# A change to a kernel

A Trainium2 kernel in raw Bass. Each change is traced through the code before it is run; then its result is given, and at the end why.

## The inputs

The reference program's inputs, by name, type and shape:

~~~text
x: float32 [1250, 512]
src: int32 [21250]
dst: int32 [21250]
edge_attr_64: float32 [21250, 64]
edge_type_32: int32 [21250]
edge_weight1: float32 [21250, 1]
L0_gnn_bases: float32 [8, 512, 512]
L0_gnn_w_comp: float32 [32, 8]
L0_gnn_h_bias: float32 [512]
L1_gnn_W1: float32 [1088, 512]
L1_gnn_b1: float32 [512]
L1_gnn_W2: float32 [512, 512]
L1_gnn_b2: float32 [512]
L1_gnn_W3: float32 [1024, 512]
L1_gnn_b3: float32 [512]
L1_gnn_W4: float32 [512, 512]
L1_gnn_b4: float32 [512]
L1_gnn_gamma: float32 [512]
L1_gnn_beta: float32 [512]
~~~

## The kernel

This version passes the check below. Parts that the changes do not touch are left out, as marked.

~~~python
from contextlib import ExitStack
import concourse.bass as bass
from concourse import mybir
F32 = mybir.dt.float32
F32R = mybir.dt.float32r
I32 = mybir.dt.int32
ALU = mybir.AluOpType
ACT = mybir.ActivationFunctionType
AX_X = mybir.AxisListType.X
P = 128
N = 1250
E = 21250
D = 512
KC = D // P
ED = 64
R = 32
NB = 8
NP = 125
NT = N // NP
NP_CUTS = (slice(0, 112), slice(112, NP))
TG = 4
GROUPS = -(-E // (P * TG * 2)) * 2
T = GROUPS * TG
# ... lines 24 to 26 left out
WN = 16
WINDOWS = -(-N // WN)
NPAD = N + WN
BR = ED
ROWS = 8
BANKS = 8
QT = P // R
TQ = T // QT
# ... lines 35 to 46 stand in the diff
def carrier(eng, turns):
    return lambda: eng.sem_inc(turns, 1)
def gnn_kernel(nc, x, src_t, dst_t, dst_e, etype, norm_t, edge_attr, bases, w_comp, h_bias, w1, b1,
               w2, b2, w3, b3, w4, b4, gamma, beta, out):
    h0_rows = nc.dram_tensor("h0_rows", [N, D], F32, kind="Internal").ap()
    xa_rows = nc.dram_tensor("xa_rows", [N, D], F32, kind="Internal").ap()
    xb_parts = nc.dram_tensor("xb_parts", [NPAD, 2, D], F32, kind="Internal").ap()
    by_tile = "(t p) f -> p t f"
    x_v = x.rearrange(by_tile, p=NP)
    out_v = out.rearrange(by_tile, p=NP)
    h0_v = h0_rows.rearrange(by_tile, p=NP)
    xa_v = xa_rows.rearrange(by_tile, p=NP)
    xb_v = xb_parts[0:N, :, :].rearrange("(t p) h f -> p t h f", p=NP)
    with ExitStack() as whole:
        def sbuf(stack, name, shape, dt=F32):
            return stack.enter_context(nc.sbuf_tensor(name, shape, dt))
        def psum(stack, name, shape):
            return stack.enter_context(nc.psum_tensor(name, shape, F32))
        def sem(stack, name):
            return stack.enter_context(nc.semaphore(name))
        src_idx = sbuf(whole, "src_idx", [P, T], I32)
        dst_idx = sbuf(whole, "dst_idx", [P, T], I32)
        dst_row = sbuf(whole, "dst_row", [P, T], I32)
        dst_rel = sbuf(whole, "dst_rel", [P, T + ROWS])
        wide = sbuf(whole, "wide", [1, 1], I32)
        win_node = sbuf(whole, "win_node", [P, T])
        iota = sbuf(whole, "iota", [P, WN])
        ident = sbuf(whole, "ident", [P, P])
        x1 = sbuf(whole, "x1", [NP, NT, D])
        layer0 = whole.enter_context(ExitStack())
        coef = sbuf(layer0, "coef", [P, T + ROWS, NB])
        with ExitStack() as st:
# ... lines 79 to 83 left out
            with ExitStack() as types:
# ... lines 85 to 88 left out
        with ExitStack() as st:
            G = sbuf(st, "G", [P, KC, NB, NPAD])
            with ExitStack() as st2:
                layer0_stages(nc, st2, sbuf, psum, sem, G, first_parts, x1, src_idx, dst_idx, dst_row,
                              dst_rel, win_node, coef, iota, ident, wide, src_t, dst_t, norm_t, etype,
                              w_comp, x_v, h0_v, h0_rows, bases, h_bias)
# ... lines 95 to 101 stand in the diff
                w2_lo = sbuf(edge_st, "w2_lo", [P, KC, D], F32R)
                wc_hi = sbuf(edge_st, "wc_hi", [P, D], F32R)
# ... lines 104 to 118 stand in the diff
    ROUNDS = 2
    TR = NT // ROUNDS
    W = TR * NP
    pieces = NB * KC
    with ExitStack() as scatter:
        rows = sbuf(scatter, "rows", [P, ROWS, D])
# ... lines 125 to 155 left out
    mv = temp(at, NT * 2, NP).rearrange("p (t k) -> p t k", k=2)
# ... lines 157 to 168 left out
    ps = psum(st, "l0_ps", [P, BANKS, 512])
# ... lines 170 to 195 left out
    rows_in = [sem(st, f"rows_in{i}") for i in range(ROWS)]
# ... lines 197 to 236 left out
    def products(eng, q, bank):
        for c in range(KC):
            mm = eng.matmul(ps[:, bank, c * NB * WN:(c + 1) * NB * WN],
# ... lines 240 to 251 left out
    with nc.Block() as block:
        @block.sync
        def _(eng):
# ... lines 255 to 277 left out
        def _(eng):
# ... lines 279 to 415 left out
        def _(eng):
# ... lines 417 to 441 left out
            def coefs(k):
# ... lines 443 to 448 left out
                own = coef[:, g0 * QT:g1 * QT, :]
# ... lines 450 to 533 left out
            general = eng.value_load(wide[0:1, 0:1], min_val=0, max_val=1)
            with eng.If(general == 0):
                starts = [eng.alloc_register(f"l0_start{k}") for k in range(TG)]
                eng.sem_inc(added, BANKS)
                def turns(i0, i1, build=True):
                    with eng.Fori(i0, i1, 1) as i:
                        for half in range(2):
                            t0 = ROWS * i + half * TG
# ... lines 542 to 580 left out
            def low_parts(g):
                s = g % 2
                eng.wait_ge(hi_at, 2 * g + 1)
                eng.tensor_tensor(wb_lo[:, s, :], wb[:, s, :], wb_hi[:, s, :].bitcast(F32),
                                  ALU.subtract).then_inc(lo_at, 1)
                eng.wait_ge(hi_at, 2 * g + 2)
                eng.tensor_tensor(g_lo[:, s, :], g_part(*divmod(g, pieces)), g_hi[:, s, :].bitcast(F32),
                                  ALU.subtract).then_inc(lo_at, 1)
            for r in range(ROUNDS):
# ... lines 590 to 595 left out
                for k in range(TR):
                    own = x1[:, r * TR + k, :]
# ... lines 598 to 614 stand in the diff
    std = sbuf(st, "std1", [NP, NT])
# ... lines 616 to 621 left out
    tp = psum(st, "tp1", [P, 2, D])
    ps = psum(st, "ab_ps", [P, 4, D])
    w1_in = [sem(st, f"w1_in{a}") for a in range(2)]
    b1_in = sem(st, "b1_in")
    edge_in = sem(st, "edge_in")
    edge_hi = sem(st, "edge_hi")
# ... lines 628 to 631 left out
    h_at = sem(st, "h1_at")
# ... lines 633 to 639 stand in the diff
    ab_at = sem(st, "ab_at")
# ... lines 641 to 644 left out
    by_chunk = "p (c n) -> p c n"
    with nc.Block() as block:
        @block.sync
        def _(eng):
            for a in range(2):
                eng.dma_start(w1ab[:, a * KC:(a + 1) * KC, :],
                              w1[a * D:(a + 1) * D, :].rearrange("(c p) n -> p c n", p=P))\
                    .then_inc(w1_in[a], 16)
# ... lines 653 to 663 stand in the diff
                eng.wait_ge(ab_at, 2 * t + 1)
                for own in NP_CUTS:
                    eng.dma_start(xa_v[own, t, :], rows_a[own, t % 2, :]).then_inc(ab_out[t % 2], 16)
                eng.wait_ge(parts_at, 2 * t + 2)
                for own in NP_CUTS:
                    eng.dma_start(xb_v[own, t, :, :], parts_b[own, t % 2, :, :].bitcast(F32))\
# ... lines 670 to 674 left out
        def _(eng):
            def h_part(t):
                eng.tensor_scalar(h1[:, t, :], x1[:, t, :], mv[:, t, 0:1], rstd[:, t:t + 1],
                                  ALU.subtract, ALU.mult).then_inc(norm_at, 1)
                eng.wait_ge(norm_at, 2 + t)
# ... lines 680 to 689 stand in the diff
                if t >= 2:
                    eng.wait_ge(ab_out[t % 2], 64 * (t // 2))
                eng.tensor_copy(rows_a[:, t % 2, :], ps[0:NP, 2 * (t % 2), :]).then_inc(ab_at, 1)
                wait(eng, parts_at, 2 * (t - 1))
                eng.tensor_tensor(rows_b[:, t % 2, :], ps[0:NP, 2 * (t % 2) + 1, :], b1b[:, :],
                                  ALU.add).then_inc(ab_at, 1)
                eng.wait_ge(parts_at, 2 * t + 1)
                eng.tensor_tensor(parts_b[:, t % 2, 1, :], rows_b[:, t % 2, :],
                                  parts_b[:, t % 2, 0, :].bitcast(F32), ALU.subtract)\
                    .then_inc(parts_at, 1)
            eng.memset(eps[:, :], EPS).then_inc(eps_at, 1)
            for t in range(NT):
                eng.bn_stats(stats[:, t, :], x1[:, t, :]).then_inc(stat, 1)
            for t in range(NT):
                eng.wait_ge(stat, t + 1)
                eng.bn_aggr(mv[:, t, :], stats[:, t, :]).then_inc(stat, 1)
# ... lines 706 to 710 left out
            for n in range(CH):
                eng.wait_ge(w1_hi_at, n + 1)
                eng.tensor_tensor(w1_lo[:, n, :], w1ab[:, n, :], w1_hi[:, n, :].bitcast(F32),
                                  ALU.subtract).then_inc(w1_lo_at, 1)
# ... lines 715 to 722 left out
            for t in range(NT):
# ... lines 724 to 726 left out
                    ht_low(t + 1)
# ... lines 728 to 742 stand in the diff
                eng.wait_ge(ab_at, 2 * t + 2)
                if t >= 2:
                    eng.wait_ge(ab_out[t % 2], 64 * (t // 2))
                eng.activation(parts_b[:, t % 2, 0, :], rows_b[:, t % 2, :], ACT.Copy)\
                    .then_inc(parts_at, 1)
            for n in range(CH):
                if n % KC == 0:
                    eng.wait_ge(w1_in[n // KC], 16)
                eng.activation(w1_hi[:, n, :], w1ab[:, n, :], ACT.Copy).then_inc(w1_hi_at, 1)
                if n == KC - 1:
                    eng.wait_ge(stat, 2 * NT)
                    eng.wait_ge(eps_at, 1)
                    eng.activation(std[:, :], mv[:, :, 1:2].squeeze(2), ACT.Sqrt, bias=eps[:, :])\
                        .then_inc(std_at, 1)
# ... lines 757 to 778 stand in the diff
                mm.then_inc(tp_done, 1)
            transposes(0)
# ... lines 781 to 787 stand in the diff
                    for c in range(KC):
                        n = a * KC + c
                        if t == 0:
# ... lines 791 to 810 stand in the diff
    dst_b = sbuf(st, "dst_b", [P, 2, TG * P], I32)
    one = sbuf(st, "one", [P, 2, TG, WN])
    idx_b = sbuf(st, "idx_b", [P, 1], I32)
    pz1 = psum(st, "pz1", [P, 2, D])
    pt = psum(st, "pt", [P, 2, D])
    pz2 = psum(st, "pz2", [P, 2, D])
    pg = psum(st, "pg", [P, 2, D])
# ... lines 818 to 846 left out
    g_one = sem(st, "g_one")
# ... lines 848 to 856 stand in the diff
        return 2 * TG * i + TG * d + k
    def count(i, d, per=16):
        return per * i + per * (d // 2 + 1)
    def steps(eng, step, first, last):
        lo, hi = 3, GROUPS - 4
        hi -= (hi - lo + 1) % 2
        for j in range(first, lo):
            step(0, j, j)
        with eng.Fori(0, (hi - lo + 1) // 2, 1) as i:
            for p in range(2):
                step(i, lo + p, None)
        for j in range(hi + 1, last + 1):
            step(0, j, j)
    def there(j, d):
        return j is None or 0 <= j + d < GROUPS
    def pe_program(eng, general):
        carry = carrier(eng, pe_turns)
        def edge_products(i, d, k):
# ... lines 875 to 879 left out
            wait(eng, z1_at, tile(i, d, k) - 1)
# ... lines 881 to 883 left out
            rows = ED if general else BR + 2 * WN
            eng.matmul(pz1[:, k % 2, :], ea_n[0:rows, s, k * P:(k + 1) * P], wx[0:rows, k, :],
                       start=False, stop=True).then_inc(z1_mm, 1)
        def transposes(i, d, k):
# ... lines 888 to 890 left out
            for c in range(KC):
                mm = eng.transpose(pt[:, k % 2, c * P:(c + 1) * P],
                                   U1[:, d % 2, k * D + c * P:k * D + (c + 1) * P], ident[:, :])
            mm.then_inc(t_mm, 1)
        def hidden_products(i, d, k):
# ... lines 896 to 898 left out
            for c in range(KC):
                for part, w in ((h_hi, w2_hi), (h_hi, w2_lo), (h_lo, w2_hi)):
                    mm = eng.matmul(pz2[:, k % 2, :], part[:, k % 2, c * P:(c + 1) * P], w[:, c, :],
# ... lines 902 to 904 left out
        def window_products(s, k):
            for c in range(KC):
                mm = eng.matmul(pg[:, k % 2, c * WN:(c + 1) * WN], U2[:, s, k * D + c * P:k * D + (c + 1) * P],
# ... lines 908 to 922 left out
        def plain_step(i, d, j):
# ... lines 924 to 931 left out
        def step(i, d, j):
            if there(j, 0):
                hidden_products(i, d, 1)
            if there(j, -2):
                sum_products(i, d - 2, 0)
                sum_products(i, d - 2, 1)
            if there(j, 3):
                edge_products(i, d + 3, 0)
            if there(j, 0):
                hidden_products(i, d, 2)
            if there(j, -2):
                sum_products(i, d - 2, 2)
            if there(j, 1):
                transposes(i, d + 1, 0)
                transposes(i, d + 1, 1)
            if there(j, 3):
                edge_products(i, d + 3, 1)
            if there(j, 0):
                hidden_products(i, d, 3)
            if there(j, -2):
                sum_products(i, d - 2, 3)
            if there(j, 1):
                hidden_products(i, d + 1, 0)
            if there(j, 3):
                edge_products(i, d + 3, 2)
            if there(j, 1):
                transposes(i, d + 1, 2)
            if there(j, 3):
# ... lines 960 to 966 stand in the diff
            eng.wait_ge(z1_at, tile(i, d, TG))
            wait(eng, t_mm, tile(i, d - 1, 0))
            eng.activation(U1[:, d % 2, :], X[:, d % 2, :], ACT.Sigmoid, scale=-1.0).then_inc(sig1, 1)
        def sigmoid_2(i, d):
            eng.wait_ge(z2_at, tile(i, d, TG))
            wait(eng, sum_mm, tile(i, d - 1, 0))
# ... lines 973 to 980 left out
        def hi_part(i, d, k):
            t = tile(i, d, k)
            eng.wait_ge(t_mm, t + 1)
            wait(eng, z2_mm, t - 1)
            eng.activation(h_hi[:, k % 2, :], pt[:, k % 2, :], ACT.Identity).then_inc(hi_at, 1)
        def plain_step(i, d, j):
# ... lines 987 to 995 left out
        def step(i, d, j):
            if there(j, -2):
                arc(U2, i, d - 2, sig2, arc2)
            if there(j, 0):
                hi_part(i, d, 1)
            if there(j, -2):
                sine(U2, i, d - 2, arc2, sin2)
            if there(j, 1):
                arc(U1, i, d + 1, sig1, arc1)
            if there(j, 0):
                hi_part(i, d, 2)
            if there(j, 1):
                sine(U1, i, d + 1, arc1, sin1)
            if there(j, -1):
                sigmoid_2(i, d - 1)
            if there(j, 0):
                hi_part(i, d, 3)
            if there(j, 2):
                sigmoid_1(i, d + 2)
            if there(j, 1):
                hi_part(i, d + 1, 0)
        steps(eng, plain_step if general else step, -2, GROUPS + 1)
    def dve_program(eng, general):
# ... lines 1019 to 1031 left out
        def preactivation(i, d, k):
# ... lines 1033 to 1037 left out
            own = X[:, d % 2, k * D:(k + 1) * D]
# ... lines 1039 to 1054 left out
        def one_hots(i, d):
            wait(eng, sum_mm, tile(i, d - 1, 0))
# ... lines 1057 to 1065 left out
        def sum_up(i, d, k):
# ... lines 1067 to 1073 left out
            else:
                eng.wait_ge(g_at, t * WINDOWS + 1)
                eng.tensor_copy(node[:, :], dst_idx[:, bass.ds(t, 1)]).then_inc(g_node, 1)
                with eng.Fori(0, WINDOWS, 1) as w:
                    n = t * WINDOWS + w
                    eng.wait_ge(g_node, n + t + 1)
                    eng.tensor_scalar(one[:, s, k, :], iota[:, :], node[:, :], None,
                                      ALU.is_equal).then_inc(g_one, 1)
                    eng.wait_ge(g_one, n + 1)
                    eng.tensor_scalar(node[:, :], node[:, :], -float(WN), None, ALU.add)\
                        .then_inc(g_node, 1)
# ... lines 1085 to 1090 stand in the diff
                for k in range(TG):
                    preactivation(i, d, k)
                times(U1, X, i, d, sin1, hid)
# ... lines 1094 to 1099 left out
        def step(i, d, j):
            if there(j, -2):
                eng.reg_load(starts, dst_row[0:1, bass.ds(tile(i, d - 2, 0), TG)])
            if there(j, 0):
                lo_part(i, d, 1)
            if there(j, 2):
                preactivation(i, d + 2, 0)
                preactivation(i, d + 2, 1)
            if there(j, 3):
                window_rows(i, d + 3)
            if there(j, 2):
                preactivation(i, d + 2, 2)
            if there(j, -2):
                times(U2, X2, i, d - 2, sin2, msg)
            if there(j, 2):
                preactivation(i, d + 2, 3)
            if there(j, 0):
                lo_part(i, d, 2)
# ... lines 1118 to 1123 stand in the diff
                lo_part(i, d, 3)
                second_preactivation(i, d, 1)
            if there(j, -2):
                sum_up(i, d - 2, 1)
            if there(j, 0):
                second_preactivation(i, d, 2)
            if there(j, 1):
                lo_part(i, d + 1, 0)
            if there(j, -1):
                one_hots(i, d - 1)
            if there(j, 0):
                second_preactivation(i, d, 3)
            if there(j, -2):
# ... lines 1137 to 1143 stand in the diff
        def rows_of_edges(i, d):
            s = d % 2
            if d >= 2:
                eng.wait_ge(a_in[s], count(i, d - 2, 64))
            wait(eng, hid, grp(i, d) - 1)
            for k in range(TG):
                t = tile(i, d, k)
                eng.indirect_dma_start(X[:, s, k * D:(k + 1) * D], None, xa_rows,
                                       bass.IndirectOffsetOnAxis(ap=src_idx[:, t:t + 1], axis=0))\
                    .then_inc(a_in[s], 16)
            if general:
                add_rows_of_nodes(i, d)
        def add_rows_of_nodes(i, d):
            s = d % 2
            eng.wait_ge(a_in[s], count(i, d, 64))
            for k in range(TG):
                t = tile(i, d, k)
                eng.tensor_copy(idx_b[:, :], dst_row[:, bass.ds(t, 1)]).then_inc(ib_at, 1)
# ... lines 1162 to 1167 left out
                own = X[:, s, k * D:(k + 1) * D]
                for h in range(2):
                    eng.tensor_tensor(own, own, XB[:, h, :], ALU.add).then_inc(xb_at, 1)
                    eng.wait_ge(xb_at, 2 * t + h + 1)
            eng.sem_inc(x_at, 1)
        def left_sides(i, d):
            s = d % 2
            eng.wait_ge(ea_in[s], count(i, d, 48))
            wait(eng, z1_mm, tile(i, d - 1, 0))
# ... lines 1177 to 1179 left out
            eng.tensor_tensor(ea_hl[0:ED, s, :], ea[0:ED, s, :], ea_n[0:ED, s, :].bitcast(F32),
                              ALU.subtract).then_inc(ea_at, 1)
        def step(i, d):
            rows_of_edges(i, d)
            left_sides(i, d + 1)
        rows_of_edges(0, 0)
        left_sides(0, 0)
# ... lines 1187 to 1192 stand in the diff
        with eng.If(general == 0):
            program(eng, 0)
        with eng.Else():
            program(eng, 1)
    with nc.Block() as block:
        @block.sync
        def _(eng):
            starts = [eng.alloc_register(f"wx_start{k}") for k in range(TG)]
            def attributes(i, d):
                s = d % 2
                wait(eng, ea_at, 3 * grp(i, d - 1))
                wait(eng, hot_at, grp(i, d - 1))
# ... lines 1205 to 1210 left out
            def windows(i, d):
                eng.reg_load(starts, dst_row[0:1, bass.ds(tile(i, d, 0), TG)])
                for k in range(TG):
                    wait(eng, z1_mm, tile(i, d - 1, k) + 1)
# ... lines 1215 to 1227 left out
        def _(eng):
            branch(eng, pool_program)
        @block.tensor
        def _(eng):
            branch(eng, pe_program)
        @block.scalar
        def _(eng):
            branch(eng, act_program)
# ... lines 1236 to 1252 stand in the diff
    ut_lo = sbuf(st, "ut_lo", [P, 2, D], F32R)
    stats = sbuf(st, "stats2", [NP, NT, 6])
    mv = sbuf(st, "mv2", [NP, NT, 2])
# ... lines 1256 to 1258 left out
    p3 = psum(st, "p3", [P, 4, D])
    pt = psum(st, "pt3", [P, 2, D])
    p4 = psum(st, "p4", [P, 2, D])
    w3_in = [sem(st, f"w3_in{c}") for c in range(KC)]
    w4_in = sem(st, "w4_in")
    w_hi_at = sem(st, "w34_hi_at")
# ... lines 1265 to 1271 stand in the diff
    s_at = sem(st, "s_at")
    quarter = sbuf(st, "quarter3", [NP, 1])
# ... lines 1274 to 1276 left out
    tp = sem(st, "tp3")
# ... lines 1278 to 1286 left out
    f1 = sem(st, "f1")
    f2 = sem(st, "f2")
    f3 = sem(st, "f3")
    stored = sem(st, "stored")
    def slot(t):
# ... lines 1292 to 1299 stand in the diff
    with nc.Block() as block:
        @block.sync
# ... lines 1302 to 1311 stand in the diff
                    eng.dma_start(out_v[own, t, :], x1[own, t, :]).then_inc(stored, 16)
            eng.wait_ge(stored, 32 * NT)
        @block.tensor
        def _(eng):
            def first(g):
                if g >= 2:
# ... lines 1318 to 1331 stand in the diff
                for t in turns[g]:
                    s, i = slot(t)
                    wait(eng, ut_lo_at, t - 1)
                    for c in range(KC):
                        mm = eng.transpose(pt[:, t % 2, c * P:c * P + NP],
                                           U[:, s, i, c * P:(c + 1) * P], ident[0:NP, 0:NP])
                    mm.then_inc(tp, 1)
                for t in turns[g]:
                    eng.wait_ge(ut_lo_at, t + 1)
                    wait(eng, y_a, t - 1)
                    for c in range(KC):
                        for n, (u, w) in enumerate(((ut_hi, w4_hi), (ut_hi, w4_lo), (ut_lo, w4_hi))):
                            mm = eng.matmul(p4[0:NP, t % 2, :], u[:, t % 2, c * P:c * P + NP],
                                            w[:, c, :], start=(c == 0 and n == 0),
                                            stop=(c == KC - 1 and n == 2))
                    mm.then_inc(mm4, 1)
            first(0)
            for g in range(len(turns)):
                if g + 1 < len(turns):
                    first(g + 1)
                if g == 0:
                    eng.wait_ge(w_lo_at, KC + 1)
# ... lines 1354 to 1360 stand in the diff
            def deviations(t0, t1):
                eng.wait_ge(aggr, t1)
                eng.activation(std[:, t0:t1], mv[:, t0:t1, 1:2].squeeze(2), ACT.Sqrt,
                               bias=eps[:, :]).then_inc(std_at, 1)
            def input_high(t):
# ... lines 1366 to 1383 stand in the diff
                eng.wait_ge(z_at, tiles[-1] + 1)
                if g >= 2:
                    eng.wait_ge(tp, turns[g - 2][-1] + 1)
                eng.activation(tiles_of(U, g), tiles_of(Z, g), ACT.Sigmoid, scale=-1.0)\
# ... lines 1388 to 1396 left out
                for t in tiles:
                    eng.wait_ge(tp, t + 1)
                    wait(eng, mm4, t - 1)
                    eng.activation(ut_hi[:, t % 2, :].rearrange(view, c=KC)[:, :, 0:NP],
                                   pt[:, t % 2, :].rearrange(view, c=KC)[:, :, 0:NP], ACT.Identity)\
# ... lines 1402 to 1405 left out
        @block.gpsimd
        def _(eng):
# ... lines 1408 to 1421 stand in the diff
                for t in turns[g]:
                    eng.wait_ge(mm4, t + 1)
# ... lines 1424 to 1430 stand in the diff
            def aggregate(t0, t1):
                for t in range(t0, t1):
                    eng.wait_ge(stat, t + 1)
                    eng.bn_aggr(mv[:, t, :], stats[:, t, :]).then_inc(aggr, 1)
            def inverse(batch, t0, t1):
                eng.wait_ge(std_at, batch + 1)
                eng.reciprocal(rstd[:, t0:t1], std[:, t0:t1]).then_inc(r_at, 1)
# ... lines 1438 to 1444 stand in the diff
                    eng.scalar_tensor_tensor(x1[:, t, :], h1[:, t, :], rstd[:, t:t + 1], x1[:, t, :],
                                             ALU.mult, ALU.add).then_inc(f3, 1)
            eng.memset(quarter[:, :], HALF_PI).then_inc(eps_at, 1)
# ... lines 1448 to 1460 stand in the diff
                    s, i = slot(t)
# ... lines 1462 to 1468 stand in the diff
                    .then_inc(u_at, 1)
# ... lines 1470 to 1478 left out
                for t in tiles:
                    eng.wait_ge(ut_at, t + 1)
                    eng.tensor_tensor(ut_lo[:, t % 2, :].rearrange(view, c=KC)[:, :, 0:NP],
                                      pt[:, t % 2, :].rearrange(view, c=KC)[:, :, 0:NP],
                                      ut_hi[:, t % 2, :].rearrange(view, c=KC)[:, :, 0:NP]
                                      .bitcast(F32), ALU.subtract).then_inc(ut_lo_at, 1)
# ... lines 1485 to 1519 left out
~~~

## The check

Each version is built for the chip and then run in the instruction-level simulator with its race detector on. The run must end, and the outputs must be finite and agree with the reference within bounds. A version can fail by a data race, a semaphore race, a deadlock, NaN or inf, wrong values, a read of memory that it has not written, or a refusal by the build. The simulator fills memory that was never written with NaN and refuses most reads of bytes that still belong to an earlier tile.

## Change 1, to the kernel above

~~~diff
--- before.py
+++ after.py
@@ -35,12 +35,25 @@
 TCH = 21
 CHUNKS = TQ // TCH
 HALF = 512 // (QT * NB)
+Z3_EARLY = 2
 HALF_PI = 1.5707963267948966
 EPS = 1e-5
 CELLS = KC * NB * NPAD
 H0_AT = CELLS - NT * D
 ET_AT = H0_AT - TQ * P
 TEMP_AT = ET_AT - P - 2 * R - 4 * 512 - 1024
+def first_half_products(eng, first_half, t, acc):
+    ht_hi, ht_lo, w3a_hi, w3a_lo, _, _, z3_mm, _ = first_half
+    for c in range(KC):
+        own = slice(c * P, c * P + NP)
+        for i, (h, w) in enumerate(((ht_hi, w3a_hi), (ht_hi, w3a_lo), (ht_lo, w3a_hi))):
+            mm = eng.matmul(acc, h[:, t, own], w[:, c, :], start=(c == 0 and i == 0),
+                            stop=(c == KC - 1 and i == 2))
+    mm.then_inc(z3_mm, 1)
+def first_half_rows(eng, first_half, t, acc):
+    b3b, z3a, z3_mm, z3_at = first_half[4:]
+    eng.wait_ge(z3_mm, t + 1)
+    eng.tensor_tensor(z3a[:, t, :], acc, b3b[:, :], ALU.add).then_inc(z3_at, 1)
 def wait(eng, sem, value):
     if not (isinstance(value, int) and value <= 0):
         eng.wait_ge(sem, value)
@@ -95,7 +108,11 @@
         layer0.close()
         with ExitStack() as st:
             h1 = sbuf(st, "h1", [NP, NT, D])
-            h1t = sbuf(st, "h1t", [P, KC, N])
+            with ExitStack() as early:
+                w1_hi = sbuf(early, "w1_hi", [P, 2 * KC, D], F32R)
+            z3a = sbuf(st, "z3a", [NP, NT, D])
+            with ExitStack() as early:
+                ht_lo = sbuf(early, "ht_lo", [P, NT, D], F32R)
             aggt = sbuf(st, "aggt", [P, KC, NPAD])
             with ExitStack() as edge_st:
                 w2_hi = sbuf(edge_st, "w2_hi", [P, KC, D], F32R)
@@ -104,15 +121,24 @@
                 wx = sbuf(edge_st, "wx", [P, TG, D], F32R)
                 b2b = sbuf(edge_st, "b2b", [P, D])
                 edge_weights = (w2_hi, w2_lo, wc_hi, wx, b2b)
+                z3_mm = sem(edge_st, "z3_mm")
+                z3_at = sem(edge_st, "z3_at")
+                with ExitStack() as early:
+                    ht_hi = sbuf(early, "ht_hi", [P, NT, D], F32R)
+                    w3a_hi = sbuf(early, "w3a_hi", [P, KC, D], F32R)
+                    w3a_lo = sbuf(early, "w3a_lo", [P, KC, D], F32R)
+                    b3b = sbuf(early, "b3b", [NP, D])
+                    first_half = (ht_hi, ht_lo, w3a_hi, w3a_lo, b3b, z3a, z3_mm, z3_at)
+                    with ExitStack() as st2:
+                        node_products(nc, st2, sbuf, psum, sem, x1, h1, first_half, edge_weights,
+                                      w1_hi, ident, w1, b1, w2, b2, w3, b3, xa_v, xb_v, xb_parts)
                 with ExitStack() as st2:
-                    node_products(nc, st2, sbuf, psum, sem, x1, h1, h1t, aggt, edge_weights, ident,
-                                  w1, b1, w2, b2, xa_v, xb_v, xb_parts)
-                with ExitStack() as st2:
-                    edge_mlp(nc, st2, sbuf, psum, sem, aggt, edge_weights, xa_rows, xb_parts,
-                             edge_attr, src_idx, dst_idx, dst_e, dst_row, dst_rel, win_node, iota, ident, wide)
+                    edge_mlp(nc, st2, sbuf, psum, sem, aggt, edge_weights, first_half, xa_rows,
+                             xb_parts, edge_attr, src_idx, dst_idx, dst_e, dst_row, dst_rel,
+                             win_node, iota, ident, wide)
             with ExitStack() as st2:
-                node_mlp(nc, st2, sbuf, psum, sem, x1, h1, h1t, aggt, ident, w3, b3, w4, b4, gamma,
-                         beta, out_v)
+                node_mlp(nc, st2, sbuf, psum, sem, x1, h1, z3a, aggt, ident, w3, w4, b4, gamma, beta,
+                         out_v)
 def layer0_stages(nc, st, sbuf, psum, sem, G, first_parts, x1, src_idx, dst_idx, dst_row, dst_rel,
                   win_node, coef, iota, ident, wide, src_t, dst_t, norm_t, etype, w_comp, x_v, h0_v,
                   h0_rows, bases, h_bias):
@@ -598,17 +624,14 @@
                     eng.tensor_tensor(own, own, b_ps[0:NP, k, :], ALU.add).then_inc(got, 1)
                 if r + 1 < ROUNDS:
                     low_parts((r + 1) * pieces + 1)
-def node_products(nc, st, sbuf, psum, sem, x1, h1, h1t, aggt, edge_weights, ident, w1, b1, w2, b2,
-                  xa_v, xb_v, xb_parts):
+def node_products(nc, st, sbuf, psum, sem, x1, h1, first_half, edge_weights, w1_hi, ident, w1, b1, w2, b2,
+                  w3, b3, xa_v, xb_v, xb_parts):
     w2_hi, w2_lo, wc_hi, wx, b2b = edge_weights
+    ht_hi, ht_lo, w3a_hi, w3a_lo, b3b, z3a, z3_mm, z3_at = first_half
     CH = 2 * KC
     w1ab = sbuf(st, "w1ab", [P, CH, D])
-    w1_hi = sbuf(st, "w1_hi", [P, CH, D], F32R)
     w1_lo = sbuf(st, "w1_lo", [P, CH, D], F32R)
-    raw2 = sbuf(st, "raw2", [P, KC, D])
     rawc = sbuf(st, "rawc", [P, D])
-    ht_hi = sbuf(st, "ht_hi", [P, 2, D], F32R)
-    ht_lo = sbuf(st, "ht_lo", [P, 2, D], F32R)
     b1b = sbuf(st, "b1b", [NP, D])
     stats = sbuf(st, "stats1", [NP, NT, 6])
     mv = sbuf(st, "mv1", [NP, NT, 2])
@@ -633,7 +656,9 @@
     w1_hi_at = sem(st, "w1_hi_at")
     w1_lo_at = sem(st, "w1_lo_at")
     tp_done = sem(st, "tp1_done")
-    ht_at = sem(st, "h1t_at")
+    w3a_in = sem(st, "w3a_in")
+    w3a_hi_at = sem(st, "w3a_hi_at")
+    w3a_lo_at = sem(st, "w3a_lo_at")
     ht_hi_at = sem(st, "ht_hi_at")
     ht_lo_at = sem(st, "ht_lo_at")
     ab_mm = sem(st, "ab_mm")
@@ -653,11 +678,18 @@
             for own in NP_CUTS:
                 eng.dma_start(b1b[own, :], b1.partition_broadcast(own.stop - own.start))\
                     .then_inc(b1_in, 16)
-            eng.dma_start(raw2[:, :, :], w2.rearrange("(c p) n -> p c n", p=P)).then_inc(edge_in, 16)
             eng.dma_start(b2b[:, :], b2.partition_broadcast(P)).then_inc(edge_in, 16)
             for half in range(2):
                 eng.dma_start(rawc[half * ED:(half + 1) * ED, :], w1[2 * D:2 * D + ED, :])\
                     .then_inc(edge_in, 16)
+            for own in NP_CUTS:
+                eng.dma_start(b3b[own, :], b3.partition_broadcast(own.stop - own.start))\
+                    .then_inc(w3a_in, 16)
+            eng.wait_ge(w1_lo_at, KC)
+            eng.dma_start(w1ab[:, 0:KC, :], w3[0:D, :].rearrange("(c p) n -> p c n", p=P))\
+                .then_inc(w3a_in, 16)
+            eng.wait_ge(w1_lo_at, CH)
+            eng.dma_start(w1ab[:, KC:CH, :], w2.rearrange("(c p) n -> p c n", p=P)).then_inc(edge_in, 16)
             eng.wait_ge(pad_at, 2)
             eng.dma_start(xb_parts[N:NPAD, :, :], pad_b[:, :, :].bitcast(F32)).then_inc(pad_out, 16)
             for t in range(NT):
@@ -680,10 +712,9 @@
                 eng.tensor_scalar(h1[:, t, :], h1[:, t, :], 0.0, None, ALU.max).then_inc(h_at, 1)
             def ht_low(t):
                 eng.wait_ge(ht_hi_at, t + 1)
-                wait(eng, ab_mm, 2 * (t - 1))
-                eng.tensor_tensor(ht_lo[:, t % 2, :].rearrange(by_chunk, c=KC)[:, :, 0:NP],
-                                  h1t[:, :, t * NP:(t + 1) * NP],
-                                  ht_hi[:, t % 2, :].rearrange(by_chunk, c=KC)[:, :, 0:NP].bitcast(F32),
+                eng.tensor_tensor(ht_lo[:, t, :].rearrange(by_chunk, c=KC)[:, :, 0:NP],
+                                  tp[:, t % 2, :].rearrange(by_chunk, c=KC)[:, :, 0:NP],
+                                  ht_hi[:, t, :].rearrange(by_chunk, c=KC)[:, :, 0:NP].bitcast(F32),
                                   ALU.subtract).then_inc(ht_lo_at, 1)
             def rows_of(t):
                 eng.wait_ge(ab_mm, 2 * t + 2)
@@ -728,15 +759,20 @@
                 rows_of(t)
                 if t == 4:
                     eng.wait_ge(edge_hi, 2)
-                    eng.tensor_tensor(w2_lo[:, :, :], raw2[:, :, :], w2_hi[:, :, :].bitcast(F32),
+                    eng.tensor_tensor(w2_lo[:, :, :], w1ab[:, KC:CH, :], w2_hi[:, :, :].bitcast(F32),
                                       ALU.subtract)
                 if t == 6:
                     for k in range(TG):
                         eng.tensor_tensor(wx[0:ED, k, :], rawc[0:ED, :],
                                           wc_hi[0:ED, :].bitcast(F32), ALU.subtract)
+            for q in range(Z3_EARLY):
+                first_half_rows(eng, first_half, q, ps[0:NP, q, :])
         @block.gpsimd
         def _(eng):
-            eng.memset(aggt[:, :, :].rearrange("p c n -> p (c n)"), 0.0)
+            eng.wait_ge(w3a_hi_at, 1)
+            for c in range(KC):
+                eng.tensor_tensor(w3a_lo[:, c, :], w1ab[:, c, :], w3a_hi[:, c, :].bitcast(F32),
+                                  ALU.subtract).then_inc(w3a_lo_at, 1)
         @block.scalar
         def _(eng):
             def high_part(t):
@@ -757,22 +793,23 @@
             for t in range(NT):
                 eng.wait_ge(tp_done, t + 1)
                 view = tp[:, t % 2, :].rearrange(by_chunk, c=KC)[:, :, 0:NP]
-                wait(eng, ab_mm, 2 * (t - 1))
-                eng.activation(ht_hi[:, t % 2, :].rearrange(by_chunk, c=KC)[:, :, 0:NP], view,
-                               ACT.Copy).then_inc(ht_at, 1)
-                eng.activation(h1t[:, :, t * NP:(t + 1) * NP], view, ACT.Copy).then_inc(ht_hi_at, 1)
+                eng.activation(ht_hi[:, t, :].rearrange(by_chunk, c=KC)[:, :, 0:NP], view,
+                               ACT.Copy).then_inc(ht_hi_at, 1)
                 if t > 0:
                     high_part(t - 1)
                 if t == 2:
                     eng.wait_ge(edge_in, 64)
-                    eng.activation(w2_hi[:, :, :], raw2[:, :, :], ACT.Copy).then_inc(edge_hi, 1)
+                    eng.activation(w2_hi[:, :, :], w1ab[:, KC:CH, :], ACT.Copy).then_inc(edge_hi, 1)
                     eng.activation(wc_hi[:, :], rawc[:, :], ACT.Copy).then_inc(edge_hi, 1)
+                if t == 4:
+                    eng.wait_ge(w3a_in, 48)
+                    eng.activation(w3a_hi[:, :, :], w1ab[:, 0:KC, :], ACT.Copy).then_inc(w3a_hi_at, 1)
             high_part(NT - 1)
         @block.tensor
         def _(eng):
             def transposes(t):
                 eng.wait_ge(h_at, t + 1)
-                wait(eng, ht_hi_at, t - 1)
+                wait(eng, ht_lo_at, t - 1)
                 for c in range(KC):
                     mm = eng.transpose(tp[:, t % 2, c * P:c * P + NP], h1[:, t, c * P:(c + 1) * P],
                                        ident[0:NP, 0:NP])
@@ -781,7 +818,6 @@
             for t in range(NT):
                 if t + 1 < NT:
                     transposes(t + 1)
-                eng.wait_ge(ht_at, t + 1)
                 eng.wait_ge(ht_lo_at, t + 1)
                 wait(eng, ab_at, 2 * (t - 1))
                 for a in range(2):
@@ -791,20 +827,25 @@
                             eng.wait_ge(w1_lo_at, n + 1)
                         for i, (h, w) in enumerate(((ht_hi, w1_hi), (ht_hi, w1_lo), (ht_lo, w1_hi))):
                             mm = eng.matmul(ps[0:NP, 2 * (t % 2) + a, :],
-                                            h[:, t % 2, c * P:c * P + NP], w[:, n, :],
+                                            h[:, t, c * P:c * P + NP], w[:, n, :],
                                             start=(c == 0 and i == 0), stop=(c == KC - 1 and i == 2))
                     mm.then_inc(ab_mm, 1)
-def edge_mlp(nc, st, sbuf, psum, sem, aggt, edge_weights, xa_rows, xb_parts, edge_attr, src_idx,
-             dst_idx, dst_e, dst_row, dst_rel, win_node, iota, ident, wide):
+            eng.wait_ge(w3a_lo_at, KC)
+            for q in range(Z3_EARLY):
+                eng.wait_ge(ab_at, 2 * (NT - 1 + q // 2))
+                first_half_products(eng, first_half, q, ps[0:NP, q, :])
+def edge_mlp(nc, st, sbuf, psum, sem, aggt, edge_weights, first_half, xa_rows, xb_parts, edge_attr,
+             src_idx, dst_idx, dst_e, dst_row, dst_rel, win_node, iota, ident, wide):
     w2_hi, w2_lo, wc_hi, wx, b2b = edge_weights
     GF = TG * D
-    X = sbuf(st, "X", [P, 2, GF])
-    XB = sbuf(st, "XB", [P, 2, D])
-    U1 = sbuf(st, "U1", [P, 2, GF])
+    z3_at = first_half[-1]
     X2 = sbuf(st, "X2", [P, 2, GF])
     U2 = sbuf(st, "U2", [P, 2, GF])
     h_hi = sbuf(st, "h_hi", [P, 2, D], F32R)
     h_lo = sbuf(st, "h_lo", [P, 2, D], F32R)
+    X = sbuf(st, "X", [P, 2, GF])
+    XB = sbuf(st, "XB", [P, 2, D])
+    U1 = sbuf(st, "U1", [P, 2, GF])
     ea = sbuf(st, "ea", [P, 2, TG * P])
     ea_hl = sbuf(st, "ea_hl", [P, 2, TG * P], F32R)
     ea_n = sbuf(st, "ea_n", [P, 2, TG * P], F32R)
@@ -848,9 +889,12 @@
     g_mm = sem(st, "g_mm")
     g_at = sem(st, "g_at")
     g_node = sem(st, "g_node")
+    agg_zero = sem(st, "agg_zero")
     pool_turns = sem(st, "l1_pool_turns")
     pe_turns = sem(st, "l1_pe_turns")
     node = sbuf(st, "l1_node", [P, 1])
+    def first_half_acc(t):
+        return (pz2 if t in (4, 5) else pg)[0:NP, t % 2, :]
     def grp(i, d):
         return 2 * i + d
     def tile(i, d, k):
@@ -960,7 +1004,25 @@
                 edge_products(i, d + 3, 3)
             if there(j, 1):
                 transposes(i, d + 1, 3)
-        steps(eng, plain_step if general else step, -3, GROUPS + 1)
+        def third_products(t0, t1):
+            for t in range(t0, t1):
+                wait(eng, z3_at, t - 1 if t > 5 else t - 3)
+                first_half_products(eng, first_half, t, first_half_acc(t))
+        third_products(Z3_EARLY, 5)
+        if general:
+            third_products(5, NT)
+            eng.wait_ge(z3_at, NT)
+            steps(eng, plain_step, -3, GROUPS + 1)
+        else:
+            step(0, -3, -3)
+            third_products(5, 6)
+            step(0, -2, -2)
+            third_products(6, 8)
+            step(0, -1, -1)
+            third_products(8, NT)
+            step(0, 0, 0)
+            eng.wait_ge(z3_at, NT)
+            steps(eng, step, 1, GROUPS + 1)
     def act_program(eng, general):
         eng.wait_ge(quarter_at, 1)
         def sigmoid_1(i, d):
@@ -1085,6 +1147,9 @@
                     eng.wait_ge(g_mm, n + 1)
                     add_window(k, w * WN).then_inc(g_at, 1)
                 eng.sem_inc(sum_mm, 1)
+        def third_rows(t0, t1):
+            for t in range(t0, t1):
+                first_half_rows(eng, first_half, t, first_half_acc(t))
         def plain_step(i, d, j):
             if there(j, 0):
                 window_rows(i, d)
@@ -1118,6 +1183,8 @@
                 second_preactivation(i, d, 0)
             if there(j, -2):
                 sum_up(i, d - 2, 0)
+            if j == -1:
+                third_rows(6, 8)
             if there(j, 1):
                 times(U1, X, i, d + 1, sin1, hid)
             if there(j, 0):
@@ -1137,7 +1204,21 @@
                 sum_up(i, d - 2, 2)
                 sum_up(i, d - 2, 3)
         eng.sem_inc(g_at if general else sum_at, 1 if general else 2)
-        steps(eng, plain_step if general else step, -4, GROUPS + 1)
+        if general:
+            third_rows(Z3_EARLY, NT)
+            eng.wait_ge(agg_zero, 1)
+            steps(eng, plain_step, -4, GROUPS + 1)
+        else:
+            step(0, -4, -4)
+            step(0, -3, -3)
+            third_rows(Z3_EARLY, 5)
+            step(0, -2, -2)
+            third_rows(5, 6)
+            step(0, -1, -1)
+            step(0, 0, 0)
+            third_rows(8, NT)
+            eng.wait_ge(agg_zero, 1)
+            steps(eng, step, 1, GROUPS + 1)
     def pool_program(eng, general):
         carry = carrier(eng, pool_turns)
         xb_rows = xb_parts.rearrange("n h f -> n (h f)")
@@ -1187,6 +1268,9 @@
         left_sides(0, 1)
         for d in range(1, GROUPS - 1):
             step(0, d)
+            if d == 2:
+                eng.wait_ge(first_half[-2], NT)
+                eng.memset(aggt[:, :, :].rearrange("p c n -> p (c n)"), 0.0).then_inc(agg_zero, 1)
         rows_of_edges(0, GROUPS - 1)
     def branch(eng, program):
         general = eng.value_load(wide[0:1, 0:1], min_val=0, max_val=1)
@@ -1236,17 +1320,17 @@
         @block.vector
         def _(eng):
             branch(eng, dve_program)
-def node_mlp(nc, st, sbuf, psum, sem, x1, h1, h1t, aggt, ident, w3, b3, w4, b4, gamma, beta, out_v):
+def node_mlp(nc, st, sbuf, psum, sem, x1, h1, z3a, aggt, ident, w3, w4, b4, gamma, beta, out_v):
     turns = [(t, t + 1) for t in range(0, NT - 2, 2)] + [(NT - 2,), (NT - 1,)]
     NORM_A = 6
     raw = sbuf(st, "raw34", [P, 2 * KC, D])
-    w3_hi = sbuf(st, "w3_hi", [P, 2 * KC, D], F32R)
-    w3_lo = sbuf(st, "w3_lo", [P, 2 * KC, D], F32R)
+    w3_hi = sbuf(st, "w3_hi", [P, KC, D], F32R)
+    w3_lo = sbuf(st, "w3_lo", [P, KC, D], F32R)
     w4_hi = sbuf(st, "w4_hi", [P, KC, D], F32R)
     w4_lo = sbuf(st, "w4_lo", [P, KC, D], F32R)
-    in_hi = sbuf(st, "in_hi", [P, 2, 2 * KC, NP], F32R)
-    in_lo = sbuf(st, "in_lo", [P, 2, 2 * KC, NP], F32R)
-    rows = sbuf(st, "rows5", [NP, 4, D])
+    in_hi = sbuf(st, "in_hi", [P, 2, KC, NP], F32R)
+    in_lo = sbuf(st, "in_lo", [P, 2, KC, NP], F32R)
+    rows = sbuf(st, "rows5", [NP, 3, D])
     Z = sbuf(st, "Z", [NP, 2, 2, D])
     U = sbuf(st, "U", [NP, 2, 2, D])
     ut_hi = sbuf(st, "ut_hi", [P, 2, D], F32R)
@@ -1265,7 +1349,7 @@
     w_lo_at = sem(st, "w34_lo_at")
     in_hi_at = sem(st, "in_hi_at")
     in_lo_at = sem(st, "in_lo_at")
-    rows_in = [sem(st, f"rows5_in{n}") for n in range(4)]
+    rows_in = [sem(st, f"rows5_in{n}") for n in range(3)]
     eps_at = sem(st, "eps2_at")
     mm3 = sem(st, "mm3")
     z_at = sem(st, "z_at")
@@ -1292,8 +1376,6 @@
         for g, tiles in enumerate(turns):
             if t in tiles:
                 return g % 2, tiles.index(t)
-    def input_part(buf, t, c0):
-        return buf[:, t % 2, c0:c0 + KC, :]
     view = "p (c n) -> p c n"
     def tiles_of(buf, g):
         return buf[:, g % 2, 0:len(turns[g]), :]
@@ -1302,10 +1384,9 @@
         def _(eng):
             w3_v = w3.rearrange("(c p) n -> p c n", p=P)
             for c in range(KC):
-                eng.dma_start(raw[:, 2 * c:2 * c + 2, :], w3_v[:, 2 * c:2 * c + 2, :])\
+                eng.dma_start(raw[:, c, :], w3_v[:, KC + c, :])\
                     .then_inc(w3_in[c], 16)
-            eng.wait_ge(w_lo_at, 2)
-            eng.dma_start(raw[:, 0:KC, :], w4.rearrange("(c p) n -> p c n", p=P)).then_inc(w4_in, 16)
+            eng.dma_start(raw[:, KC:2 * KC, :], w4.rearrange("(c p) n -> p c n", p=P)).then_inc(w4_in, 16)
             for t in range(NT):
                 eng.wait_ge(f3, t + 1)
                 for own in NP_CUTS:
@@ -1318,14 +1399,14 @@
                     eng.wait_ge(z_at, turns[g - 2][-1] + 1)
                 for t in turns[g]:
                     s, i = slot(t)
-                    eng.wait_ge(in_lo_at, 2 * t + 2)
-                    for c in range(2 * KC):
-                        if t == 0 and c % 2 == 0:
-                            eng.wait_ge(w_lo_at, c // 2 + 1)
+                    eng.wait_ge(in_lo_at, t + 1)
+                    for c in range(KC):
+                        if t == 0:
+                            eng.wait_ge(w_lo_at, c + 1)
                         for n, (h, w) in enumerate(((in_hi, w3_hi), (in_hi, w3_lo), (in_lo, w3_hi))):
                             mm = eng.matmul(p3[0:NP, 2 * s + i, :], h[:, t % 2, c, :], w[:, c, :],
                                             start=(c == 0 and n == 0),
-                                            stop=(c == 2 * KC - 1 and n == 2))
+                                            stop=(c == KC - 1 and n == 2))
                     mm.then_inc(mm3, 1)
             def second(g):
                 eng.wait_ge(u_at, g + 1)
@@ -1354,7 +1435,7 @@
                 second(g)
         @block.scalar
         def _(eng):
-            for n, v in enumerate((b3, b4, gamma, beta)):
+            for n, v in enumerate((b4, gamma, beta)):
                 for own in NP_CUTS:
                     eng.dma_start(rows[own, n, :], v.partition_broadcast(own.stop - own.start))\
                         .then_inc(rows_in[n], 16)
@@ -1366,18 +1447,17 @@
                 if t < NT:
                     wait(eng, mm3, t - 1)
                     nodes = slice(t * NP, (t + 1) * NP)
-                    for c0, source in ((0, h1t), (KC, aggt)):
-                        eng.activation(input_part(in_hi, t, c0), source[:, :, nodes], ACT.Identity)\
-                            .then_inc(in_hi_at, 1)
+                    eng.activation(in_hi[:, t % 2, :, :], aggt[:, :, nodes], ACT.Identity)\
+                        .then_inc(in_hi_at, 1)
             input_high(0)
             for c in range(KC):
                 eng.wait_ge(w3_in[c], 16)
-                eng.activation(w3_hi[:, 2 * c:2 * c + 2, :], raw[:, 2 * c:2 * c + 2, :], ACT.Identity)\
+                eng.activation(w3_hi[:, c, :], raw[:, c, :], ACT.Identity)\
                     .then_inc(w_hi_at, 1)
             input_high(1)
             input_high(2)
             eng.wait_ge(w4_in, 16)
-            eng.activation(w4_hi[:, :, :], raw[:, 0:KC, :], ACT.Identity).then_inc(w_hi_at, 1)
+            eng.activation(w4_hi[:, :, :], raw[:, KC:2 * KC, :], ACT.Identity).then_inc(w_hi_at, 1)
             input_high(3)
             eng.wait_ge(eps_at, 2)
             for g, tiles in enumerate(turns):
@@ -1408,14 +1488,13 @@
             for t in range(NT):
                 wait(eng, mm3, t - 1)
                 nodes = slice(t * NP, (t + 1) * NP)
-                for n, (c0, source) in enumerate(((0, h1t), (KC, aggt))):
-                    eng.wait_ge(in_hi_at, 2 * t + n + 1)
-                    eng.tensor_tensor(input_part(in_lo, t, c0), source[:, :, nodes],
-                                      input_part(in_hi, t, c0).bitcast(F32), ALU.subtract)\
-                        .then_inc(in_lo_at, 1)
+                eng.wait_ge(in_hi_at, t + 1)
+                eng.tensor_tensor(in_lo[:, t % 2, :, :], aggt[:, :, nodes],
+                                  in_hi[:, t % 2, :, :].bitcast(F32), ALU.subtract)\
+                    .then_inc(in_lo_at, 1)
                 if t == 0:
-                    eng.wait_ge(rows_in[3], 32)
-                eng.tensor_tensor(x1[:, t, :], x1[:, t, :], rows[:, 3, :], ALU.add).then_inc(f1, 1)
+                    eng.wait_ge(rows_in[2], 32)
+                eng.tensor_tensor(x1[:, t, :], x1[:, t, :], rows[:, 2, :], ALU.add).then_inc(f1, 1)
         @block.vector
         def _(eng):
             def y_part(g):
@@ -1424,7 +1503,7 @@
                     eng.tensor_tensor(h1[:, t, :], h1[:, t, :], p4[0:NP, t % 2, :], ALU.add)\
                         .then_inc(y_a, 1)
                     eng.wait_ge(y_a, t + 1)
-                    eng.tensor_tensor(h1[:, t, :], h1[:, t, :], rows[:, 1, :], ALU.add)\
+                    eng.tensor_tensor(h1[:, t, :], h1[:, t, :], rows[:, 0, :], ALU.add)\
                         .then_inc(y_at, 1)
                     eng.wait_ge(y_at, t + 1)
                     eng.bn_stats(stats[:, t, :], h1[:, t, :]).then_inc(stat, 1)
@@ -1438,7 +1517,7 @@
                 eng.wait_ge(r_at, batch + 1)
             def normalise(t0, t1):
                 for t in range(t0, t1):
-                    eng.scalar_tensor_tensor(h1[:, t, :], h1[:, t, :], mv[:, t, 0:1], rows[:, 2, :],
+                    eng.scalar_tensor_tensor(h1[:, t, :], h1[:, t, :], mv[:, t, 0:1], rows[:, 1, :],
                                              ALU.subtract, ALU.mult).then_inc(f2, 1)
                     eng.wait_ge(f2, t + 1)
                     eng.wait_ge(f1, t + 1)
@@ -1448,13 +1527,13 @@
             eng.memset(eps[:, :], EPS).then_inc(eps_at, 1)
             for c in range(KC):
                 eng.wait_ge(w_hi_at, c + 1)
-                eng.tensor_tensor(w3_lo[:, 2 * c:2 * c + 2, :], raw[:, 2 * c:2 * c + 2, :],
-                                  w3_hi[:, 2 * c:2 * c + 2, :].bitcast(F32), ALU.subtract)\
+                eng.tensor_tensor(w3_lo[:, c, :], raw[:, c, :], w3_hi[:, c, :].bitcast(F32),
+                                  ALU.subtract)\
                     .then_inc(w_lo_at, 1)
             eng.wait_ge(w_hi_at, KC + 1)
-            eng.tensor_tensor(w4_lo[:, :, :], raw[:, 0:KC, :], w4_hi[:, :, :].bitcast(F32),
+            eng.tensor_tensor(w4_lo[:, :, :], raw[:, KC:2 * KC, :], w4_hi[:, :, :].bitcast(F32),
                               ALU.subtract).then_inc(w_lo_at, 1)
-            for n in range(4):
+            for n in range(3):
                 eng.wait_ge(rows_in[n], 32)
             for g, tiles in enumerate(turns):
                 for t in tiles:
@@ -1462,7 +1541,7 @@
                     eng.wait_ge(mm3, t + 1)
                     if g >= 2:
                         eng.wait_ge(u_at, g - 1)
-                    eng.tensor_tensor(Z[:, s, i, :], p3[0:NP, 2 * s + i, :], rows[:, 0, :], ALU.add)\
+                    eng.tensor_tensor(Z[:, s, i, :], p3[0:NP, 2 * s + i, :], z3a[:, t, :], ALU.add)\
                         .then_inc(z_at, 1)
                 eng.wait_ge(t_at, g + 1)
                 eng.tensor_tensor(tiles_of(U, g), tiles_of(U, g), tiles_of(Z, g), ALU.mult)\
~~~

### Trace

1. The diff, in order.
 - Constants: `Z3_EARLY = 2`, plus helpers `first_half_products` and `first_half_rows` (`z3_mm`, `z3_at`, `z3a`, `b3b`).
 - Allocation: `w1_hi` is released before `z3a`, and `ht_lo` before `aggt`. `ht_hi`, `w3a_hi`, `w3a_lo`, `b3b` are released before the `edge_mlp` stack. `h1t` goes.
 - `node_products`: `raw2` goes. `w1ab` is reloaded with w3's first half and w2. `ht_hi`/`ht_lo` become full size, `ht_lo` is made from `tp`, Pool makes `w3a_lo`, and products 0 and 1 are added.
 - `edge_mlp`: `X2, U2, h_hi, h_lo` now come first. Products 2 to 9 go into `pg`/`pz2` between PE steps, their rows on DVE, and the `aggt` memset at Pool's `d == 2`.
 - `node_mlp`: only w3's second half is used, `z3a` replaces the b3 row, and semaphore counts and `rows` indices shrink.

2. Does reloading `w1ab` overwrite live data? The first reload waits `w1_lo_at >= KC`. DVE makes each `w1_lo` chunk after `w1_hi_at`, so both readers of chunks 0 to 3 are done. The second waits `CH` = 8. `edge_in` reaches 16+32+16 = 64 and ACT waits 64. `w3a_in` reaches 32+16 = 48 and ACT waits 48. Closed.

3. Is `tp` reused too early? `transposes(t)` waits `ht_lo_at >= t - 1`. For t=2 that is 1, so tile 0's low part has been read, and that read waited on tile 0's high part. Slot t%2 is free.

4. Does `z3a` overwrite a live `w1_hi`? `z3a` takes 10*512*4 = 20480 B over 16384 B. Rows 0 and 1 are written after `z3_mm` 1 and 2. Those increments follow every matmul that reads `w1_hi`, and the Trainium skill (TensorE: Matmul & The Clock Gate) states that matmuls complete in program order. Closed.

5. What lies over `ht_lo`? It is 20480 B. `aggt` is 4*1266*4 = 20256 B, and `w2_hi` is allocated next. With allocation back to back, `w2_hi` starts 224 B before the end of `ht_lo`, which is element 5064, or column 456 of tile 9. `ht_low(9)` writes columns 384 to 508 for c=3, so it overwrites `w2_hi[:, 0, 0:53]`, which ACT wrote at t == 2. DVE's `w2_lo` at t == 4 precedes that write, and the `ht_hi_at` wait of `ht_low(9)` leads back through ACT and PE to `h_part(9)`, which DVE issues after `w2_lo`, so there is no race here, but later hidden products would read wrong weights. Rounding of each size up to 256 B would hide this overlap, and the allocator's alignment is not printed.

6. What does the `edge_mlp` stack cover? Offsets from the shared base:
 - Early: `ht_hi` 0..20480, `w3a_hi` ..28672, `w3a_lo` 28672..36864, `b3b` 36864..38912.
 - New: `X2` 0..16384, `U2` ..32768, `h_hi` 32768..36864, `h_lo` 36864..40960.

 All sizes are multiples of 2048. So `h_hi` slot 0 is `w3a_lo` chunk 2, slot 1 is chunk 3, and `h_lo` slot 0 is `b3b`. `X`, `XB`, `U1` begin at 40960, clear of everything early.

7. Are `X2` and `U2` written too early? X2 slot 0 is first written in DVE step 0, over `ht_hi` tiles 0 to 3, whose products are finished. U2 slot 0 is first written by `sigmoid_2` for group 0, in ACT step 1, over tiles 8 and 9 and the start of `w3a_hi`. It needs `z2_at` 4, hence hidden products of PE step 0, after `third_products(8, NT)`. Closed.

8. Is `h_hi` written before the last early product? On the path where `general` is 0, PE runs `step(0, -1, -1)` and then `third_products(8, NT)`. PE step -1 issues transposes of group 0, tiles 0 to 3, and `hidden_products(0, 0)`. ACT step -1 ends with `hi_part` for tile 0, which overwrites `w3a_lo` chunk 2 while products 8 and 9 still need it.

9. Is the overlap ordered? Tile 1: ACT `hi_part` waits `t_mm` 2. PE `edge_products` for group 2, tile 3 waits `z1_at` 11-1 = 10. DVE reaches 10 only in step 0 after `lo_part(0,1)`, which consumes the tile 1 high part. That write is therefore ordered before product 8: wrong data, but not a race.

10. Tile 2: `hi_part` waits `t_mm >= 3` and `z2_mm >= 1`. Both increments come from PE step -1, before product 8. It writes `h_hi` slot 0, which is `w3a_lo` chunk 2. PE's `z1_at` 10 needs only `preactivation(2,0)` and `(2,1)` in DVE step 0, ahead of `lo_part(0,2)`. Product 8 waits `z3_at` 7, supplied in DVE step -1. The first waits in lines 888 to 898 are left out, but reuse of two slots calls for tile 0's and tile 1's high parts, not tile 2's. ACT's write and PE's reads in products 8 and 9 have nothing between them.

11. `b3b`: DVE step -1 runs `lo_part` of tile 0 into `h_lo` slot 0, and `third_rows(8, NT)` reads `b3b` after step 0. The write comes first in DVE's program, so the bias of rows 8 and 9 is replaced by low parts. That alone gives wrong values.

12. Deadlock? PE step 0 needs `z1_at` 14 from DVE step 1. DVE first needs `z3_mm` 10, issued before PE step 0, and `agg_zero`. Pool reaches d == 2 with `hid` 1 from DVE step -1, then sees `z3_mm` 10. No cycle.

13. PSUM: t=4,5 use `pz2`. Product 7 waits `z3_at` 6, so both have been read before hidden product 0. `pg` t=8 and 9 wait 7 and 8, and window products start only in step 2, past `z3_at >= NT`. Closed.

14. `node_mlp` counts: `in_hi_at` t+1, `in_lo_at` t+1, `w_lo_at` c+1 then KC+1, `rows_in` 32 each. `raw` halves are disjoint, so the dropped wait for w4 is not needed. All consistent.

15. Weighing: steps 5, 8 and 11 forecast wrong data under stack placement, seen only when outputs are compared. Step 10 is an unordered write and read of the same SBUF bytes, which a race detector meets during the run. The forecast is a data race between ACT's `h_hi` write for tile 2 and PE's read of `w3a_lo`, with wrong values next in rank.

Verdict before the run: it fails with a data race (chance of passing: 7 in 100).

### Result

The version read memory that it had not written, or went out of bounds.

~~~text
RuntimeError: Attempt to read data for sbuf tensor w2_hi (id: 39) accessed memory that's potentially conflicting with
  - ht_lo (line 75, 
~~~

## Trying a fix

Step 5: `ht_lo` needs 20480 B and `aggt` covers 20256 B, so `w2_hi` shares 224 B, as the message, cut after "line 75", names. Reserve those 56 floats. Steps 8 to 11 found the same early reuse in `h_hi` and `h_lo`; finish products and rows first.

~~~diff
--- before.py
+++ after.py
@@ -115,4 +115,5 @@
                 ht_lo = sbuf(early, "ht_lo", [P, NT, D], F32R)
             aggt = sbuf(st, "aggt", [P, KC, NPAD])
+            sbuf(st, "ht_lo_tail", [P, NT * D - KC * NPAD])
             with ExitStack() as edge_st:
                 w2_hi = sbuf(edge_st, "w2_hi", [P, KC, D], F32R)
@@ -1018,7 +1019,6 @@
             third_products(5, 6)
             step(0, -2, -2)
-            third_products(6, 8)
+            third_products(6, NT)
             step(0, -1, -1)
-            third_products(8, NT)
             step(0, 0, 0)
             eng.wait_ge(z3_at, NT)
@@ -1185,5 +1185,5 @@
                 sum_up(i, d - 2, 0)
             if j == -1:
-                third_rows(6, 8)
+                third_rows(6, NT)
             if there(j, 1):
                 times(U1, X, i, d + 1, sin1, hid)
@@ -1217,5 +1217,4 @@
             step(0, -1, -1)
             step(0, 0, 0)
-            third_rows(8, NT)
             eng.wait_ge(agg_zero, 1)
             steps(eng, step, 1, GROUPS + 1)
~~~

The tail keeps `w2_hi` clear of `ht_lo`. Products 6 to 9 now precede PE step -1, and rows 6 to 9 precede the first `times` and `lo_part`, so `w3a_lo` and `b3b` are read before reuse. Product 9 waits only for row 7, which needs nothing from PE step -1. The risks are the space for 224 B more, likely available, and waits in left-out lines that could close a cycle. Chance of passing: 83 in 100.

The patched version passed the check.

The run confirms that the four edits together pass, though the patched version was not run on a chip. The patch cures the printed overlaps: `ht_lo_tail` keeps `w2_hi` off `ht_lo`, and products and rows 8 and 9 come before `h_hi` and `h_lo` reuse their operands. The reordering was not tested alone. It gives up 224 B per partition and the placing of products 8 and 9 after PE step -1.

## Why change 1 failed

The rule is the check's own: most reads of bytes that another tile still holds are refused. The refused read is likely the first hidden product, since `ht_low(9)` writes its columns after `w2_lo` is made at `t == 4`. The printed part of the message names neither instruction nor engine.

Before the change, `ht_lo` was `[P, 2, D]` in the stack of `node_products`, above the edge weights, and was released only after that call.

A chip would be harmed too (not run): the code leaves low parts of `h1` in 53 columns of the first w2 chunk, and every hidden product uses that chunk.

The trace in hindsight. Step 5 found the overlap with the right bytes, but held it open with "Rounding of each size up to 256 B would hide this overlap". Step 15 then ranked it as "seen only when outputs are compared". The check refuses most reads of bytes that still belong to another tile, as it did here, so the consequence assigned was wrong. Step 11 likely makes the same slip, as its overwritten `b3b` could meet that refusal at the read. Step 9 is right that its write is ordered, but the later read of those bytes could be refused too.

The order was printed. The race of step 10 needs the read in product 8, PE issues tile 0's hidden product before it, in step -1, and that product already reads `w2_hi[:, 0, :]`. The reported fault is therefore met before the forecast race.

The faults of steps 8 to 11 remain sound as traced, but no run showed them. The patched version removes them along with the reported one, so its pass does not show what they would have done alone.

To carry over. When a buffer is released early so that later ones take its bytes, add up both in bytes and see which later buffer its tail reaches. Where the checker tracks ownership, rank the overlap by the first read of the overwritten bytes, not by the final output.
